# Run-time choice between the late-tile path and the general path of the attention and FFN kernel, from a flag computed on the mask

A Trainium2 kernel in raw Bass, reviewed for correctness before it was run.

## The reference

~~~python
import numpy as np
import jax
import jax.numpy as jnp
def _softmax(x, axis=-1):
    return jax.nn.softmax(x, axis=axis)
def _gelu(x):
    return jax.nn.gelu(x, approximate=True)
def _silu(x):
    return jax.nn.silu(x)
def _sigmoid(x):
    return jax.nn.sigmoid(x)
def _layernorm(x, axis=-1, eps=1e-05):
    m = jnp.mean(x, axis=axis, keepdims=True)
    v = jnp.var(x, axis=axis, keepdims=True)
    return (x - m) / jnp.sqrt(v + eps)
def _scatter_add(tgt, idx, src, axis=0):
    return tgt.at[idx].add(src)
def _segment_sum(src, seg, n):
    return jax.ops.segment_sum(src, seg, n)
kernel_name = 'mk_adaln_ffn_d1_seqx_r4_333706'
def setup_inputs(seed: int=0):
    np.random.seed(seed)
    _w = jnp.asarray
    def _rec_inputs():
        import jax
        import jax.numpy as jnp
        _rk = jax.random.key(seed)
        x = -0.0002928 + 1 * jax.random.normal(jax.random.fold_in(_rk, 1), (8, 512, 256), jnp.float32)
        _lenS = 512 - jax.random.randint(jax.random.fold_in(_rk, 7), (8,), 0, max(1, 512 // 4) + 1, jnp.int32)
        _lenS2 = 512 - jax.random.randint(jax.random.fold_in(_rk, 8), (8,), 0, max(1, 512 // 4) + 1, jnp.int32)
        fside_16xSxS_0 = -5.72187e-05 + 0.999849 * jax.random.normal(jax.random.fold_in(_rk, 11), (16, 512, 512), jnp.float32)
        cond_64 = -0.0265395 + 0.99382 * jax.random.normal(jax.random.fold_in(_rk, 13), (8, 64), jnp.float32)
        _validS = jnp.arange(512)[None, :] < _lenS[:, None]
        _validS2 = jnp.arange(512)[None, :] < _lenS2[:, None]
        _causal = jnp.tril(jnp.ones((512, 512), dtype=bool))
        mask_BxS_bk0 = jnp.logical_not(jnp.broadcast_to(_validS[:, :], (8, 512)))
        return (x, fside_16xSxS_0, cond_64, mask_BxS_bk0)
    x, fside_16xSxS_0, cond_64, mask_BxS_bk0 = _rec_inputs()
    def _L0_cond_setup():
        import jax, jax.numpy as jnp
        import numpy as np
        B, N, DIM, H, DH = (2, 512, 256, 16, 64)
        INNER = H * DH
        EPS = 1e-05
        def layernorm(x, g):
            mean = jnp.mean(x, axis=-1, keepdims=True)
            var = jnp.var(x, axis=-1, keepdims=True)
            return (x - mean) * jax.lax.rsqrt(var + EPS) * g
        key = jax.random.key(seed)
        ks = jax.random.split(key, 10)
        x = jax.random.normal(ks[0], (B, N, DIM), dtype=jnp.float32)
        attn_bias = jax.random.normal(ks[1], (H, N, N), dtype=jnp.float32)
        mask = jax.random.randint(ks[2], (B, N), 0, 2).astype(bool)
        g_in = jnp.ones((DIM,), dtype=jnp.float32)
        null_attn_bias = jax.random.normal(ks[3], (H,), dtype=jnp.float32)
        null_kv = jax.random.normal(ks[4], (2, DH), dtype=jnp.float32)
        Wq = jax.random.normal(ks[5], (DIM, INNER), dtype=jnp.float32) * 0.02
        Wkv = jax.random.normal(ks[6], (DIM, 2 * DH), dtype=jnp.float32) * 0.02
        Wo = jax.random.normal(ks[7], (INNER, DIM), dtype=jnp.float32) * 0.02
        g_out = jnp.ones((DIM,), dtype=jnp.float32)
        return {'x': x, 'attn_bias': attn_bias, 'mask': mask, 'g_in': g_in, 'null_attn_bias': null_attn_bias, 'null_kv': null_kv, 'Wq': Wq, 'Wkv': Wkv, 'Wo': Wo, 'g_out': g_out}
    _L0_cond_all = _L0_cond_setup()
    _L0_cond_in = {k: v for k, v in _L0_cond_all.items() if k in ('g_in', 'null_attn_bias', 'Wq', 'Wkv', 'Wo', 'g_out')}
    del _L0_cond_all
    def _L0_ffn_setup():
        import jax, jax.numpy as jnp
        import numpy as np
        key = jax.random.key(seed)
        ks = jax.random.split(key, 5)
        B, S, D_in, D_out, E, R = (4, 256, 256, 256, 8, 16)
        x = jax.random.normal(ks[0], (B, S, D_in), dtype=jnp.float32)
        weight = jax.random.normal(ks[1], (D_out, D_in), dtype=jnp.float32) / np.sqrt(D_in)
        gate_w = jax.random.normal(ks[2], (E, D_in), dtype=jnp.float32) / np.sqrt(D_in)
        lora_U = jax.random.normal(ks[3], (E, R, D_in), dtype=jnp.float32) / np.sqrt(D_in)
        lora_V = jax.random.normal(ks[4], (E, D_out, R), dtype=jnp.float32) / np.sqrt(R)
        return {'x': x, 'weight': weight, 'gate_w': gate_w, 'lora_U': lora_U, 'lora_V': lora_V}
    _L0_ffn_all = _L0_ffn_setup()
    _L0_ffn_in = {k: v for k, v in _L0_ffn_all.items() if k in ('weight', 'gate_w', 'lora_U', 'lora_V')}
    del _L0_ffn_all
    return {'x': x, 'fside_16xSxS_0': fside_16xSxS_0, 'cond_64': cond_64, 'mask_BxS_bk0': mask_BxS_bk0, 'L0_cond_g_in': _L0_cond_in['g_in'], 'L0_cond_null_attn_bias': _L0_cond_in['null_attn_bias'], 'L0_cond_Wq': _L0_cond_in['Wq'], 'L0_cond_Wkv': _L0_cond_in['Wkv'], 'L0_cond_Wo': _L0_cond_in['Wo'], 'L0_cond_g_out': _L0_cond_in['g_out'], 'L0_ffn_weight': _L0_ffn_in['weight'], 'L0_ffn_gate_w': _L0_ffn_in['gate_w'], 'L0_ffn_lora_U': _L0_ffn_in['lora_U'], 'L0_ffn_lora_V': _L0_ffn_in['lora_V']}
def reference(x, fside_16xSxS_0, cond_64, mask_BxS_bk0, L0_cond_g_in, L0_cond_null_attn_bias, L0_cond_Wq, L0_cond_Wkv, L0_cond_Wo, L0_cond_g_out, L0_ffn_weight, L0_ffn_gate_w, L0_ffn_lora_U, L0_ffn_lora_V):
    import jax
    import jax.numpy as jnp
    def _L0_cond_ref(x, attn_bias, mask, g_in, null_attn_bias, null_kv, Wq, Wkv, Wo, g_out):
        import jax, jax.numpy as jnp
        import numpy as np
        B, N, DIM, H, DH = (2, 512, 256, 16, 64)
        INNER = H * DH
        EPS = 1e-05
        def layernorm(x, g):
            mean = jnp.mean(x, axis=-1, keepdims=True)
            var = jnp.var(x, axis=-1, keepdims=True)
            return (x - mean) * jax.lax.rsqrt(var + EPS) * g
        b, n, _ = x.shape
        scale = DH ** (-0.5)
        xn = layernorm(x, g_in)
        q = (xn @ Wq).reshape(b, n, H, DH).transpose(0, 2, 1, 3) * scale
        kv = xn @ Wkv
        k, v = (kv[..., :DH], kv[..., DH:])
        nk = jnp.broadcast_to(null_kv[0], (b, 1, DH))
        nv = jnp.broadcast_to(null_kv[1], (b, 1, DH))
        k = jnp.concatenate([nk, k], axis=1)
        v = jnp.concatenate([nv, v], axis=1)
        sim = jnp.einsum('bhid,bjd->bhij', q, k)
        null_col = jnp.broadcast_to(null_attn_bias[:, None, None], (H, n, 1))
        bias = jnp.concatenate([null_col, attn_bias], axis=-1)
        sim = sim + bias
        neg = -jnp.finfo(sim.dtype).max
        j = n + 1
        causal_mask = jnp.triu(jnp.ones((n, j), dtype=bool), k=j - n + 1)
        sim = jnp.where(causal_mask, neg, sim)
        mask_p = jnp.pad(mask, ((0, 0), (1, 0)), constant_values=True)
        sim = jnp.where(mask_p[:, None, None, :], sim, neg)
        attn = jax.nn.softmax(sim, axis=-1)
        out = jnp.einsum('bhij,bjd->bhid', attn, v)
        out = out.transpose(0, 2, 1, 3).reshape(b, n, INNER)
        out = out @ Wo
        return layernorm(out, g_out)
    def _L0_ffn_ref(x, weight, gate_w, lora_U, lora_V):
        import jax, jax.numpy as jnp
        import numpy as np
        scaling = 1.0 / lora_U.shape[1]
        B, S, D_in = x.shape
        xt = x.reshape(-1, D_in)
        gate = jax.nn.softmax(xt @ gate_w.T, axis=-1)
        base = xt @ weight.T
        t = jnp.einsum('nh,erh->ner', xt, lora_U)
        lora = jnp.einsum('ne,eor,ner->no', gate, lora_V, t)
        out = base + scaling * lora
        return out.reshape(B, S, -1)
    x = x + _L0_ffn_ref(_L0_cond_ref(x, fside_16xSxS_0, mask_BxS_bk0, L0_cond_g_in, L0_cond_null_attn_bias, cond_64, L0_cond_Wq, L0_cond_Wkv, L0_cond_Wo, L0_cond_g_out), L0_ffn_weight, L0_ffn_gate_w, L0_ffn_lora_U, L0_ffn_lora_V)
    return x
_drawn_inputs = setup_inputs
def setup_inputs(seed=0):
    import zlib
    import numpy as np
    out = dict(_drawn_inputs(seed))
    spreads = {'L0_cond_g_in': (1.0, 0.2), 'L0_cond_g_out': (1.0, 0.2)}
    factors = {}
    for name, (base, spread) in spreads.items():
        noise = np.random.default_rng([zlib.crc32(name.encode()), seed]).standard_normal(out[name].shape)
        drawn = base * np.exp(spread * noise) if base else spread * noise
        out[name] = jnp.asarray(drawn.astype(out[name].dtype))
    for name, factor in factors.items():
        out[name] = (out[name] * factor).astype(out[name].dtype)
    return out
~~~

## The kernel before

This version passed the check below.

~~~python
from contextlib import ExitStack
import concourse.bass as bass
from concourse import mybir
ALU = mybir.AluOpType
ACT = mybir.ActivationFunctionType
AX = mybir.AxisListType
F32 = mybir.dt.float32
BF16 = mybir.dt.bfloat16
U8 = mybir.dt.uint8
I32 = mybir.dt.int32
P = 128
B, N, D = 8, 512, 256
H, DH = 16, 64
INNER = H * DH
DC = D // P
MC = INNER // P
QT = N // P
E, R = 8, 16
EPS = 1e-5
SCALE = DH ** -0.5
FAR = 1e30
FW = D + E * R + E
PART = 4
TAIL = ((0, "out"), (1, "norm"), (2, "ffn"), (2, "gate"), (3, "lora"), (3, "store"))
class Layout:
    def __init__(self, late):
        self.late = late
        self.rounds = 1 if late else B
        self.preps = 2 if late else 1
        self.tiles = PART * self.preps
        self.nk = [P if late else P * (t + 1) for t in range(self.tiles)]
        self.k0 = [P * (t % PART) if late else 0 for t in range(self.tiles)]
        self.units = []
        for t in range(self.tiles):
            per = {P: 4, 2 * P: 2}.get(self.nk[t], 1)
            self.units += [(t, h, per) for h in range(0, H, per)]
        self.nu = len(self.units)
        self.first_side = 1 if late else 0
        self.sides = self.tiles + self.first_side
        last = {}
        for u, (t, h, per) in enumerate(self.units):
            last[t, h // 8] = u + 3
        self.side = {}
        def put(step, piece):
            self.side.setdefault(step, []).append(piece)
        if late:
            for k, name in TAIL:
                put(k, (name, -1, 0))
        for t in range(self.tiles):
            for hf in range(2):
                put(last[t, hf] - 1, ("den", t, hf))
                put(last[t, hf], ("ctx", t, hf))
                put(last[t, hf] + 1, ("turn", t, hf))
            for k, name in TAIL:
                put(last[t, 1] + 2 + k, (name, t, 0))
        self.steps = max(self.side) + 1
        order = ["out", "norm", "ffn", "gate", "lora", "store", "den", "ctx", "turn"]
        for pieces in self.side.values():
            pieces.sort(key=lambda x: (x[1], order.index(x[0]), x[2]))
def attention_ffn(nc, x_d, bias_d, cond_d, mask_d, g_in_d, nb_d, wq_d, wkv_d, wo_d, g_out_d,
                  w_d, gate_d, u_d, v_d, out_d):
    ctx = ExitStack()
    with ctx:
        def sb(name, shape, dt=F32):
            return ctx.enter_context(nc.sbuf_tensor(name, shape, dt))
        def bank(name):
            return ctx.enter_context(nc.psum_tensor(name, [P, 512], F32))
        def sem(name):
            return ctx.enter_context(nc.semaphore(name))
        x_all = sb("x_all", [P, B, QT, D])
        ident = sb("ident", [P, P])
        wq = sb("wq", [P, DC, INNER])
        wkk = sb("wkk", [P, DC, P])
        wvn = sb("wvn", [P, DC, DH + H])
        wo = sb("wo", [P, MC, D])
        wcat = sb("wcat", [P, DC, FW])
        vcat = sb("vcat", [P, D])
        g_in = sb("g_in", [P, DC])
        g_out = sb("g_out", [P, DC])
        null_k = sb("null_k", [P, DH])
        null_v = sb("null_v", [P, DH])
        null_vt = sb("null_vt", [P, 1])
        null_ctx = sb("null_ctx", [P, P])
        null_bias = sb("null_bias", [P, H])
        y_null = sb("y_null", [P, D])
        pick = sb("pick", [P, P], BF16)
        mask_far = sb("mask_far", [P, B, N], BF16)
        xn = sb("xn", [P, PART, D])
        xn_t = sb("xn_t", [P, DC, N])
        q_all = sb("q_all", [P, MC, N])
        kt_all = sb("kt_all", [P, 2, N])
        v_all = sb("v_all", [P, 2, PART, DH])
        ns_all = sb("ns_all", [P, 2, PART, H])
        scores = sb("scores", [P, 3, 512])
        probs = sb("probs", [P, 3, 512])
        probs_t = sb("probs_t", [P, 2, 512])
        attn = sb("attn", [P, 2, 512])
        null_part = sb("null_part", [P, 2, 512])
        attn_t = sb("attn_t", [P, MC, P])
        xt = sb("xt", [P, D])
        xt_t = sb("xt_t", [P, DC, P])
        tg = sb("tg", [P, E * R])
        tg_t = sb("tg_t", [P, P])
        stat = sb("stat", [P, PART, 6])
        mv = sb("mv", [P, PART, 2])
        rstd = sb("rstd", [P, PART])
        half = sb("half", [P, PART])
        neg_max = sb("neg_max", [P, 2, H])
        sums = sb("sums", [P, 2, H])
        small = sb("small", [P, 5, 2, 8])
        ostat = sb("ostat", [P, 6])
        omv = sb("omv", [P, 2])
        orstd = sb("orstd", [P, 1])
        gate_s = sb("gate_s", [P, 4, E])
        big = sb("big", [P, H * P * (1 + 2 + 3 + 4)])
        starts = [0, H * P, 3 * H * P, 6 * H * P]
        bias_all = [big[:, s:s + H * P * (j + 1)].rearrange("p (h k) -> p h k", h=H)
                    for j, s in enumerate(starts)]
        o = [0]
        def carve(n):
            o[0] += n
            return big[:, o[0] - n:o[0]]
        bias_late = carve(H * P).rearrange("p (h k) -> p h k", h=H)
        q_late = carve(MC * N).rearrange("p (m n) -> p m n", m=MC)
        kt_late = carve(2 * N).rearrange("p (e n) -> p e n", e=2)
        w_raw = carve(2 * D).rearrange("p (o d) -> p o d", o=2)
        u_raw = carve(D)
        gate_raw = carve(D)
        v_raw = carve(2 * E * R).rearrange("p (o n) -> p o n", o=2)
        wkv_raw = carve(DC * P).rearrange("p (c n) -> p c n", c=DC)
        wqk = carve(DC * INNER).rearrange("p (c h e) -> p c h e", c=DC, h=H)
        mask_raw = carve(B * N // 4).bitcast(U8).rearrange("p (b n) -> p b n", b=B)
        s_bank = [bank("s_bank0"), bank("s_bank1")]
        t_bank = [bank("t_bank0"), bank("t_bank1")]
        c_bank = [bank("c_bank0"), bank("c_bank1")]
        x_bank = bank("x_bank")
        m_bank = bank("m_bank")
        q_banks = s_bank + t_bank
        NAMES = """x_late_in x_rest_in wq_in wkv_in small_in mask_in bias_in bias_in0 bias_in1 bias_in2 bias_in3 wo_in ffn_in
            ident_zero ident_ready consts_ready wq_scaled wkk_ready wqk_ready null_q_ready bias_neg
            bias_ready mask_ready ffn_ps0 ffn_ps1 wcat_ready vcat_ps vcat_ready null_ctx_ready
            stats_done mv_done var_done rstd_done xn_done xnt_ps xnt_dve xnt_act k_ps kt_done v_ps v_done
            q_ps q_act q_dve s_ps scores_done exp_done t_ps probs_t_done pv_done
            delta_done p0_done den_done rden_done p0n_done null_part_done attn_mul_done attn_done
            attn_t_ps attn_t_done o_ps ostat_done omv_done ovar_done orstd_done xt_done xtt_ps xtt_done
            f_ps gmax_done gexp_done grec_done gate_done tg_done tgt_ps tgt_done y_ps y_done rest_done
            stored wait_taken""".split()
        s = {n: sem(n) for n in NAMES}
        def at(r, per, n):
            return r * per + n
        def held(eng, r):
            if not isinstance(r, int):
                eng.sem_inc(s["wait_taken"], 1)
        def q_of(p):
            return q_late if p else q_all
        def kt_of(p):
            return kt_late if p else kt_all
        block = ctx.enter_context(nc.Block())
        def sp_setup(eng):
            eng.dma_start(x_all[:, :, QT - 1, :],
                          x_d[:, (QT - 1) * P:, :].rearrange("b p d -> p b d")).then_inc(s["x_late_in"], 16)
            eng.dma_start(wkv_raw, wkv_d.rearrange("(c p) n -> p c n", c=DC)).then_inc(s["wkv_in"], 16)
            eng.dma_start(wq[:, :, :], wq_d.rearrange("(c p) n -> p c n", c=DC)).then_inc(s["wq_in"], 16)
            eng.dma_start(bias_late, bias_d[:, (QT - 1) * P:, (QT - 1) * P:]
                          .rearrange("h p k -> p h k")).then_inc(s["bias_in"], 16)
            for b in range(B):
                eng.dma_start(x_all[:, b, 0:QT - 1, :],
                              x_d[b, 0:(QT - 1) * P, :].rearrange("(t p) d -> p t d", p=P)).then_inc(s["x_rest_in"], 16)
        def act_setup_dma(eng):
            with nc.allow_non_contiguous_dma("gains and the null value, one word a partition"):
                eng.dma_start(g_in[:, :], g_in_d.rearrange("(c p) -> p c", c=DC)).then_inc(s["small_in"], 16)
                eng.dma_start(g_out[:, :], g_out_d.rearrange("(c p) -> p c", c=DC)).then_inc(s["small_in"], 16)
                for e in range(2):
                    eng.dma_start(null_vt[e * DH:(e + 1) * DH, :], cond_d[1:2, :].rearrange("a p -> p a")).then_inc(s["small_in"], 16)
            eng.dma_start(null_k[:, :], cond_d[0:1, :].to_broadcast((P, DH))).then_inc(s["small_in"], 16)
            eng.dma_start(null_v[:, :], cond_d[1:2, :].to_broadcast((P, DH))).then_inc(s["small_in"], 16)
            eng.dma_start(null_bias[:, :], nb_d.rearrange("(a h) -> a h", a=1).to_broadcast((P, H))).then_inc(s["small_in"], 16)
            eng.dma_start(mask_raw.rearrange("p b n -> p (b n)"),
                          mask_d.rearrange("(a b) n -> a (b n)", a=1).to_broadcast((P, B * N))).then_inc(s["mask_in"], 16)
            eng.dma_start(w_raw, w_d.rearrange("(o p) d -> p o d", p=P)).then_inc(s["ffn_in"], 16)
            eng.dma_start(u_raw, u_d.rearrange("e r d -> (e r) d")).then_inc(s["ffn_in"], 16)
            eng.dma_start(gate_raw[0:E, :], gate_d).then_inc(s["ffn_in"], 16)
            for c in range(2):
                eng.dma_start(v_raw[:, c, :].rearrange("p (e r) -> p e r", e=E),
                              v_d[:, c * P:(c + 1) * P, :].rearrange("e p r -> p e r")).then_inc(s["ffn_in"], 16)
            eng.dma_start(wo[:, :, :], wo_d.rearrange("(m p) n -> p m n", m=MC)).then_inc(s["wo_in"], 16)
        SMALL = 7 * 16
        def pool_setup(eng):
            g = nc.gpsimd
            g.memset(ident[:, :], 0.0).then_inc(s["ident_zero"], 1)
            eng.wait_ge(s["ident_zero"], 1)
            g.affine_select(out=ident[:, :], in_=ident[:, :], compare_op=ALU.not_equal, fill=1.0, base=0,
                            pattern=[[-1, P]], channel_multiplier=1).then_inc(s["ident_ready"], 1)
            g.memset(pick[:, :], 0.0)
            g.memset(half[:, :], -0.5)
            g.memset(kt_all[:, :, :], 0.0)
            g.memset(kt_late, 0.0).then_inc(s["consts_ready"], 1)
            eng.wait_ge(s["consts_ready"], 1)
            g.memset(pick[0:1, :], 1.0).then_inc(s["consts_ready"], 1)
            eng.wait_ge(s["small_in"], SMALL)
            for c in range(DC):
                eng.wait_ge(s["wq_scaled"], c + 1)
                g.tensor_tensor(wqk[:, c, :, :], wq[:, c, :].rearrange("p (h e) -> p h e", h=H),
                                null_k[:, None, :].to_broadcast((P, H, DH)), ALU.mult).then_inc(s["wqk_ready"], 1)
            eng.wait_ge(s["bias_neg"], 1)
            g.affine_select(out=bias_late, in_=bias_late, compare_op=ALU.is_ge, fill=FAR, base=0,
                            pattern=[[0, H], [-1, P]], channel_multiplier=1).then_inc(s["bias_ready"], 1)
        def pool_general_bias(eng):
            for j in range(QT):
                eng.wait_ge(s["bias_neg"], 2 + j)
                own = bias_all[j][:, :, j * P:(j + 1) * P]
                nc.gpsimd.affine_select(out=own, in_=own, compare_op=ALU.is_ge, fill=FAR, base=0,
                                        pattern=[[0, H], [-1, P]], channel_multiplier=1).then_inc(s["bias_ready"], 1)
        def pool_round(eng, L, r):
            g = nc.gpsimd
            for p in range(L.preps):
                eng.wait_ge(s["var_done"], at(r, L.preps, p + 1))
                g.tensor_tensor(rstd[:, :], mv[:, :, 1], half[:, :], ALU.pow).then_inc(s["rstd_done"], 1)
            for n in range(L.steps):
                for name, t, hf in L.side.get(n, ()):
                    i = 2 * t + hf
                    if name == "den":
                        eng.wait_ge(s["p0n_done"], at(r, 2 * L.tiles, i + 1))
                        g.tensor_tensor(null_part[:, hf, :].rearrange("p (h e) -> p h e", h=8),
                                        small[:, 3, hf, :].unsqueeze(2).to_broadcast((P, 8, DH)),
                                        null_v[:, None, :].to_broadcast((P, 8, DH)), ALU.mult).then_inc(s["null_part_done"], 1)
                    if name == "ctx":
                        eng.wait_ge(s["null_part_done"], at(r, 2 * L.tiles, i + 1))
                        eng.wait_ge(s["attn_mul_done"], at(r, 2 * L.tiles, i + 1))
                        g.tensor_tensor(attn[:, hf, :], attn[:, hf, :], null_part[:, hf, :], ALU.add).then_inc(s["attn_done"], 1)
                    if name == "out":
                        k = t + L.first_side
                        eng.wait_ge(s["ovar_done"], at(r, L.sides, k + 1))
                        g.tensor_tensor(orstd[:, :], omv[:, 1:2], half[:, 0:1], ALU.pow).then_inc(s["orstd_done"], 1)
                    if name == "store" and t < 0:
                        eng.wait_ge(s["y_done"], 1)
                        eng.wait_ge(s["x_rest_in"], 16 * B)
                        for b in range(B):
                            part = x_all[:, b, 0:QT - 1, :]
                            g.tensor_tensor(part, part, y_null[:, None, :].to_broadcast((P, QT - 1, D)),
                                            ALU.add).then_inc(s["rest_done"], 1)
        def dve_setup(eng):
            v = nc.vector
            eng.wait_ge(s["small_in"], SMALL)
            eng.wait_ge(s["wkv_in"], 16)
            for c in range(DC):
                v.tensor_scalar(wkk[:, c, 0:DH], wkv_raw[:, c, 0:DH], g_in[:, c:c + 1], None, ALU.mult)
                v.tensor_scalar(wkk[:, c, DH:P], wkv_raw[:, c, 0:DH], g_in[:, c:c + 1], None, ALU.mult)
                last = v.tensor_scalar(wvn[:, c, 0:DH], wkv_raw[:, c, DH:P], g_in[:, c:c + 1], None, ALU.mult)
            last.then_inc(s["wkk_ready"], 1)
            eng.wait_ge(s["wq_in"], 16)
            for c in range(DC):
                v.tensor_scalar(wq[:, c, :], wq[:, c, :], g_in[:, c:c + 1], -SCALE, ALU.mult, ALU.mult).then_inc(s["wq_scaled"], 1)
            v.tensor_copy(null_ctx[:, :], null_vt[:, 0:1].to_broadcast((P, P))).then_inc(s["null_ctx_ready"], 1)
            eng.wait_ge(s["bias_in"], 16)
            v.tensor_scalar(bias_late, bias_late, -1.0, None, ALU.mult).then_inc(s["bias_neg"], 1)
            eng.wait_ge(s["mask_in"], 16)
            v.tensor_scalar(mask_far[:, :, (QT - 1) * P:], mask_raw[:, :, (QT - 1) * P:], -FAR, FAR, ALU.mult, ALU.add).then_inc(s["mask_ready"], 1)
            for c in range(DC):
                eng.wait_ge(s["wqk_ready"], c + 1)
                v.tensor_reduce(wvn[:, c, DH:DH + H], wqk[:, c, :, :], axis=AX.X, op=ALU.add).then_inc(s["null_q_ready"], 1)
            for c, bk in enumerate((x_bank, m_bank)):
                eng.wait_ge(s[f"ffn_ps{c}"], 1)
                v.tensor_scalar(wcat[:, c, :], bk[:, 0:FW], g_out[:, c:c + 1], None, ALU.mult).then_inc(s["wcat_ready"], 1)
            eng.wait_ge(s["vcat_ps"], 1)
            v.tensor_scalar(vcat[:, :], x_bank[:, 0:D], 1.0 / R, None, ALU.mult).then_inc(s["vcat_ready"], 1)
        def dve_general_setup(eng):
            v = nc.vector
            v.tensor_scalar(mask_far[:, :, 0:(QT - 1) * P], mask_raw[:, :, 0:(QT - 1) * P], -FAR, FAR, ALU.mult, ALU.add).then_inc(s["mask_ready"], 1)
            for j in range(QT):
                eng.wait_ge(s[f"bias_in{j}"], 16)
                v.tensor_scalar(bias_all[j], bias_all[j], -1.0, None, ALU.mult).then_inc(s["bias_neg"], 1)
        def dve_round(eng, L, r):
            v = nc.vector
            for p in range(L.preps):
                for j in range(PART):
                    t = PART * p + j
                    xin = x_all[:, t, QT - 1, :] if L.late else x_all[:, r, j, :]
                    if p:
                        eng.wait_ge(s["xn_done"], at(r, L.tiles, PART * p))
                    v.bn_stats(stat[:, j, :], xin).then_inc(s["stats_done"], 1)
                for j in range(PART):
                    eng.wait_ge(s["stats_done"], at(r, L.tiles, PART * p + j + 1))
                    held(eng, r)
                    v.bn_aggr(mv[:, j, :], stat[:, j, :]).then_inc(s["mv_done"], 1)
                eng.wait_ge(s["mv_done"], at(r, L.tiles, PART * p + PART))
                v.tensor_scalar(mv[:, :, 1], mv[:, :, 1], EPS, None, ALU.add).then_inc(s["var_done"], 1)
                eng.wait_ge(s["rstd_done"], at(r, L.preps, p + 1))
                if p:
                    eng.wait_ge(s["xnt_ps"], at(r, 2 * L.preps, 2 * p))
                for j in range(PART):
                    t = PART * p + j
                    xin = x_all[:, t, QT - 1, :] if L.late else x_all[:, r, j, :]
                    v.tensor_scalar(xn[:, j, :], xin, mv[:, j, 0:1], rstd[:, j:j + 1], ALU.subtract, ALU.mult).then_inc(s["xn_done"], 1)
                eng.wait_ge(s["xnt_ps"], at(r, 2 * L.preps, 2 * p + 1))
                v.tensor_copy(xn_t[:, 0, :], t_bank[0][:, :]).then_inc(s["xnt_dve"], 1)
                eng.wait_ge(s["v_ps"], at(r, L.preps, p + 1))
                both = c_bank[1][:, 0:PART * (DH + H)].rearrange("p (j n) -> p j n", j=PART)
                v.tensor_copy(v_all[:, p, :, :], both[:, :, 0:DH])
                v.tensor_tensor(ns_all[:, p, :, :], both[:, :, DH:], null_bias[:, None, :].to_broadcast((P, PART, H)),
                                ALU.subtract).then_inc(s["v_done"], 1)
                for m in range(1, MC, 2):
                    eng.wait_ge(s["q_ps"], at(r, MC * L.preps, MC * p + m + 1))
                    v.tensor_copy(q_of(p)[:, m, :], q_banks[m % 4][:, :]).then_inc(s["q_dve"], 1)
            def scores_of(u):
                t, h0, per = L.units[u]
                nk = L.nk[t]
                eng.wait_ge(s["s_ps"], at(r, L.nu, u + 1))
                if u >= 3:
                    eng.wait_ge(s["exp_done"], at(r, L.nu, u - 2))
                if u == 0:
                    eng.wait_ge(s["v_done"], at(r, L.preps, L.preps))
                    eng.wait_ge(s["bias_ready"], 1 if L.late else 1 + QT)
                held(eng, r)
                for i in range(per):
                    h = h0 + i
                    bias = bias_late[:, h, :] if L.late else bias_all[t][:, h, :]
                    last = v.tensor_tensor_reduce(
                        out=scores[:, u % 3, i * nk:(i + 1) * nk], in0=s_bank[u % 2][:, i * nk:(i + 1) * nk], in1=bias,
                        scale=1.0, scalar=ns_all[:, t // PART, t % PART, h:h + 1], op0=ALU.add, op1=ALU.min,
                        accum_out=neg_max[:, t % 2, h:h + 1])
                last.then_inc(s["scores_done"], 1)
            def probs_t_of(u):
                t, _, per = L.units[u]
                w = per * L.nk[t]
                eng.wait_ge(s["t_ps"], at(r, L.nu, u + 1))
                if u >= 2:
                    eng.wait_ge(s["pv_done"], at(r, L.nu, u - 1))
                v.tensor_copy(probs_t[:, u % 2, 0:w], t_bank[u % 2][:, 0:w]).then_inc(s["probs_t_done"], 1)
            last_unit = {(t, h // 8): u for u, (t, h, _) in enumerate(L.units)}
            for n in range(L.steps):
                if n < L.nu:
                    scores_of(n)
                if 2 <= n < L.nu + 2:
                    probs_t_of(n - 2)
                for name, t, hf in L.side.get(n, ()):
                    i, k = 2 * t + hf, t + L.first_side
                    hs = slice(8 * hf, 8 * hf + 8)
                    if name == "den":
                        eng.wait_ge(s["scores_done"], at(r, L.nu, last_unit[t, hf] + 1))
                        v.tensor_tensor(small[:, 0, hf, :], neg_max[:, t % 2, hs], ns_all[:, t // PART, t % PART, hs],
                                        ALU.subtract).then_inc(s["delta_done"], 1)
                        eng.wait_ge(s["p0_done"], at(r, 2 * L.tiles, i + 1))
                        eng.wait_ge(s["exp_done"], at(r, L.nu, last_unit[t, hf] + 1))
                        v.tensor_tensor(small[:, 2, hf, :], small[:, 1, hf, :], sums[:, t % 2, hs], ALU.add).then_inc(s["den_done"], 1)
                        eng.wait_ge(s["den_done"], at(r, 2 * L.tiles, i + 1))
                        v.reciprocal(small[:, 4, hf, :], small[:, 2, hf, :]).then_inc(s["rden_done"], 1)
                        eng.wait_ge(s["rden_done"], at(r, 2 * L.tiles, i + 1))
                        v.tensor_tensor(small[:, 3, hf, :], small[:, 1, hf, :], small[:, 4, hf, :], ALU.mult).then_inc(s["p0n_done"], 1)
                    if name == "ctx":
                        eng.wait_ge(s["pv_done"], at(r, L.nu, last_unit[t, hf] + 1))
                        if t:
                            eng.wait_ge(s["attn_t_ps"], at(r, 2 * L.tiles, i - 1))
                        v.tensor_tensor(attn[:, hf, :].rearrange("p (h e) -> p h e", h=8),
                                        c_bank[hf][:, :].rearrange("p (h e) -> p h e", h=8),
                                        small[:, 4, hf, :].unsqueeze(2).to_broadcast((P, 8, DH)), ALU.mult).then_inc(s["attn_mul_done"], 1)
                    if name == "out":
                        eng.wait_ge(s["o_ps"], at(r, L.sides, k + 1))
                        v.bn_stats(ostat[:, :], m_bank[:, 0:D]).then_inc(s["ostat_done"], 1)
                        eng.wait_ge(s["ostat_done"], at(r, L.sides, k + 1))
                        held(eng, r)
                        v.bn_aggr(omv[:, :], ostat[:, :]).then_inc(s["omv_done"], 1)
                        eng.wait_ge(s["omv_done"], at(r, L.sides, k + 1))
                        v.tensor_scalar(omv[:, 1:2], omv[:, 1:2], EPS, None, ALU.add).then_inc(s["ovar_done"], 1)
                    if name == "norm":
                        eng.wait_ge(s["orstd_done"], at(r, L.sides, k + 1))
                        v.tensor_scalar(xt[:, :], m_bank[:, 0:D], omv[:, 0:1], orstd[:, 0:1],
                                        ALU.subtract, ALU.mult).then_inc(s["xt_done"], 1)
                    if name == "gate":
                        eng.wait_ge(s["f_ps"], at(r, L.sides, k + 1))
                        v.tensor_reduce(gate_s[:, 0, 0:1], m_bank[:, D + E * R:FW], axis=AX.X, op=ALU.max,
                                        negate=True).then_inc(s["gmax_done"], 1)
                        eng.wait_ge(s["gexp_done"], at(r, L.sides, k + 1))
                        v.reciprocal(gate_s[:, 0, 2:3], gate_s[:, 0, 1:2]).then_inc(s["grec_done"], 1)
                        eng.wait_ge(s["grec_done"], at(r, L.sides, k + 1))
                        v.tensor_scalar(gate_s[:, 2, :], gate_s[:, 1, :], gate_s[:, 0, 2:3], None, ALU.mult).then_inc(s["gate_done"], 1)
                        eng.wait_ge(s["gate_done"], at(r, L.sides, k + 1))
                        v.tensor_tensor(tg[:, :].rearrange("p (e q) -> p e q", e=E),
                                        m_bank[:, D:D + E * R].rearrange("p (e q) -> p e q", e=E),
                                        gate_s[:, 2, :].unsqueeze(2).to_broadcast((P, E, R)), ALU.mult).then_inc(s["tg_done"], 1)
                    if name == "store":
                        eng.wait_ge(s["y_ps"], at(r, L.sides, k + 1))
                        if t < 0:
                            v.tensor_copy(y_null[:, :], m_bank[:, 0:D]).then_inc(s["y_done"], 1)
                        else:
                            row = x_all[:, t, QT - 1, :] if L.late else x_all[:, r, t, :]
                            v.tensor_tensor(row, m_bank[:, 0:D], row, ALU.add).then_inc(s["y_done"], 1)
        def act_round(eng, L, r):
            a = nc.scalar
            for p in range(L.preps):
                eng.wait_ge(s["xnt_ps"], at(r, 2 * L.preps, 2 * p + 2))
                a.activation(xn_t[:, 1, :], t_bank[1][:, :], ACT.Copy).then_inc(s["xnt_act"], 1)
                eng.wait_ge(s["k_ps"], at(r, L.preps, p + 1))
                a.activation(kt_of(p)[0:DH, 0, :], c_bank[0][0:DH, :], ACT.Copy)
                a.activation(kt_of(p)[DH:P, 1, :], c_bank[0][DH:P, :], ACT.Copy).then_inc(s["kt_done"], 1)
                for m in range(0, MC, 2):
                    eng.wait_ge(s["q_ps"], at(r, MC * L.preps, MC * p + m + 1))
                    a.activation(q_of(p)[:, m, :], q_banks[m % 4][:, :], ACT.Copy).then_inc(s["q_act"], 1)
            for n in range(L.steps):
                if n < L.nu:
                    t, h0, per = L.units[n]
                    nk = L.nk[t]
                    eng.wait_ge(s["scores_done"], at(r, L.nu, n + 1))
                    if n >= 3:
                        eng.wait_ge(s["t_ps"], at(r, L.nu, n - 2))
                    for i in range(per):
                        h = h0 + i
                        last = a.activation(probs[:, n % 3, i * nk:(i + 1) * nk], scores[:, n % 3, i * nk:(i + 1) * nk],
                                            ACT.Exp, bias=neg_max[:, t % 2, h:h + 1], scale=-1.0,
                                            accum_out=sums[:, t % 2, h:h + 1])
                    last.then_inc(s["exp_done"], 1)
                for name, t, hf in L.side.get(n, ()):
                    i, k = 2 * t + hf, t + L.first_side
                    if name == "den":
                        eng.wait_ge(s["delta_done"], at(r, 2 * L.tiles, i + 1))
                        a.activation(small[:, 1, hf, :], small[:, 0, hf, :], ACT.Exp).then_inc(s["p0_done"], 1)
                    if name == "turn":
                        eng.wait_ge(s["attn_t_ps"], at(r, 2 * L.tiles, i + 1))
                        a.activation(attn_t[:, 4 * hf:4 * hf + 4, :], x_bank[:, :].rearrange("p (m q) -> p m q", m=4),
                                     ACT.Copy).then_inc(s["attn_t_done"], 1)
                    if name == "norm":
                        eng.wait_ge(s["xtt_ps"], at(r, L.sides, k + 1))
                        a.activation(xt_t[:, :, :], x_bank[:, 0:D].rearrange("p (c q) -> p c q", c=DC), ACT.Copy).then_inc(s["xtt_done"], 1)
                    if name == "gate":
                        eng.wait_ge(s["gmax_done"], at(r, L.sides, k + 1))
                        a.activation(gate_s[:, 1, :], m_bank[:, D + E * R:FW], ACT.Exp, bias=gate_s[:, 0, 0:1],
                                     accum_out=gate_s[:, 0, 1:2]).then_inc(s["gexp_done"], 1)
                    if name == "lora":
                        eng.wait_ge(s["tgt_ps"], at(r, L.sides, k + 1))
                        a.activation(tg_t[:, :], x_bank[:, 0:P], ACT.Copy).then_inc(s["tgt_done"], 1)
        def pe_setup(eng):
            pe = nc.tensor
            eng.wait_ge(s["ident_ready"], 1)
            eng.wait_ge(s["ffn_in"], 16 * 5)
            for c, bk in enumerate((x_bank, m_bank)):
                cols = slice(c * P, (c + 1) * P)
                for o2 in range(2):
                    pe.transpose(bk[:, o2 * P:(o2 + 1) * P], w_raw[:, o2, cols], ident[:, :])
                pe.transpose(bk[:, D:D + P], u_raw[:, cols], ident[:, :])
                pe.transpose(bk[:, D + P:FW], gate_raw[0:E, cols], ident[0:E, 0:E]).then_inc(s[f"ffn_ps{c}"], 1)
            eng.wait_ge(s["wcat_ready"], 1)
            pe.transpose(x_bank[:, 0:P], v_raw[:, 0, :], ident[:, :])
            pe.transpose(x_bank[:, P:D], v_raw[:, 1, :], ident[:, :]).then_inc(s["vcat_ps"], 1)
        def pe_round(eng, L, r, first):
            pe = nc.tensor
            for p in range(L.preps):
                for c in range(DC):
                    if c == 0 and p:
                        eng.wait_ge(s["q_act"], at(r, 4 * L.preps, 4 * p))
                        eng.wait_ge(s["q_dve"], at(r, 4 * L.preps, 4 * p))
                    for j in range(PART):
                        if c == 0:
                            eng.wait_ge(s["xn_done"], at(r, L.tiles, PART * p + j + 1))
                        last = pe.transpose(t_bank[c][:, j * P:(j + 1) * P], xn[:, j, c * P:(c + 1) * P], ident[:, :])
                    last.then_inc(s["xnt_ps"], 1)
                eng.wait_ge(s["xnt_dve"], at(r, L.preps, p + 1))
                eng.wait_ge(s["xnt_act"], at(r, L.preps, p + 1))
                if first and p == 0:
                    eng.wait_ge(s["wkk_ready"], 1)
                for c in range(DC):
                    last = pe.matmul(c_bank[0][:, :], wkk[:, c, :], xn_t[:, c, :], start=(c == 0), stop=(c == DC - 1))
                last.then_inc(s["k_ps"], 1)
                if first and p == 0:
                    eng.wait_ge(s["null_q_ready"], DC)
                if p:
                    eng.wait_ge(s["v_done"], at(r, L.preps, p))
                for j in range(PART):
                    for c in range(DC):
                        last = pe.matmul(c_bank[1][:, j * (DH + H):(j + 1) * (DH + H)], xn_t[:, c, j * P:(j + 1) * P],
                                         wvn[:, c, :], start=(c == 0), stop=(c == DC - 1))
                last.then_inc(s["v_ps"], 1)
                for m in range(MC):
                    if m >= 4:
                        eng.wait_ge(s["q_dve" if m % 2 else "q_act"], at(r, 4 * L.preps, 4 * p + m // 2 - 1))
                    for c in range(DC):
                        last = pe.matmul(q_banks[m % 4][:, :], wq[:, c, m * P:(m + 1) * P], xn_t[:, c, :],
                                         start=(c == 0), stop=(c == DC - 1))
                    last.then_inc(s["q_ps"], 1)
            eng.wait_ge(s["q_act"], at(r, 4 * L.preps, 4 * L.preps))
            eng.wait_ge(s["q_dve"], at(r, 4 * L.preps, 4 * L.preps))
            eng.wait_ge(s["kt_done"], at(r, L.preps, L.preps))
            eng.wait_ge(s["v_done"], at(r, L.preps, L.preps))
            if first:
                eng.wait_ge(s["mask_ready"], 1 if L.late else 2)
                eng.wait_ge(s["consts_ready"], 2)
                eng.wait_ge(s["null_ctx_ready"], 1)
                eng.wait_ge(s["vcat_ready"], 1)
                eng.wait_ge(s["wcat_ready"], 2)
                eng.wait_ge(s["wo_in"], 16)
            last_unit = {(t, h // 8): u for u, (t, h, _) in enumerate(L.units)}
            for n in range(L.steps):
                if n < L.nu:
                    t, h0, per = L.units[n]
                    nk, k0, p, j = L.nk[t], L.k0[t], t // PART, t % PART
                    bk = s_bank[n % 2]
                    if n >= 2:
                        eng.wait_ge(s["scores_done"], at(r, L.nu, n - 1))
                    if L.late:
                        far = mask_far[:, t, (QT - 1) * P:]
                    else:
                        far = mask_far[:, r, 0:nk]
                    pe.matmul(bk[:, 0:per * nk], pick[:, :], far.unsqueeze(1).to_broadcast((P, per, nk)), start=True, stop=False)
                    if per == 1:
                        last = pe.matmul(bk[:, 0:nk], q_of(p)[:, h0 // 2, j * P:(j + 1) * P],
                                         kt_of(p)[:, h0 % 2, k0:k0 + nk], start=False, stop=True)
                    else:
                        for i in range(0, per, 2):
                            last = pe.matmul(bk[:, i * nk:(i + 2) * nk].rearrange("p (e k) -> p e k", e=2),
                                             q_of(p)[:, (h0 + i) // 2, j * P:(j + 1) * P],
                                             kt_of(p)[:, :, k0:k0 + nk], start=False, stop=(i == per - 2))
                    last.then_inc(s["s_ps"], 1)
                if 2 <= n < L.nu + 2:
                    u = n - 2
                    t, h0, per = L.units[u]
                    eng.wait_ge(s["exp_done"], at(r, L.nu, u + 1))
                    if u >= 2:
                        eng.wait_ge(s["probs_t_done"], at(r, L.nu, u - 1))
                    for i in range(per * L.nk[t] // P):
                        last = pe.transpose(t_bank[u % 2][:, i * P:(i + 1) * P], probs[:, u % 3, i * P:(i + 1) * P], ident[:, :])
                    last.then_inc(s["t_ps"], 1)
                if 3 <= n < L.nu + 3:
                    u = n - 3
                    t, h0, per = L.units[u]
                    nb = L.nk[t] // P
                    eng.wait_ge(s["probs_t_done"], at(r, L.nu, u + 1))
                    if h0 % 8 == 0 and t:
                        eng.wait_ge(s["attn_mul_done"], at(r, 2 * L.tiles, 2 * (t - 1) + h0 // 8 + 1))
                    for i in range(per):
                        h = h0 + i
                        for kb in range(nb):
                            last = pe.matmul(c_bank[h // 8][:, (h % 8) * DH:(h % 8 + 1) * DH],
                                             probs_t[:, u % 2, (i * nb + kb) * P:(i * nb + kb + 1) * P],
                                             v_all[:, t // PART, L.k0[t] // P + kb, :], start=(kb == 0), stop=(kb == nb - 1))
                    last.then_inc(s["pv_done"], 1)
                for name, t, hf in L.side.get(n, ()):
                    i, k = 2 * t + hf, t + L.first_side
                    if name == "turn":
                        eng.wait_ge(s["attn_done"], at(r, 2 * L.tiles, i + 1))
                        if i:
                            eng.wait_ge(s["attn_t_done"], at(r, 2 * L.tiles, i))
                        if k:
                            eng.wait_ge(s["xtt_done"], at(r, L.sides, x_reads(L, n, t, hf)[0]))
                            eng.wait_ge(s["tgt_done"], at(r, L.sides, x_reads(L, n, t, hf)[1]))
                        for m in range(4):
                            last = pe.transpose(x_bank[:, m * P:(m + 1) * P], attn[:, hf, m * P:(m + 1) * P], ident[:, :])
                        last.then_inc(s["attn_t_ps"], 1)
                    if name == "out":
                        if t >= 0:
                            eng.wait_ge(s["attn_t_done"], at(r, 2 * L.tiles, 2 * t + 2))
                        if k:
                            eng.wait_ge(s["y_done"], at(r, L.sides, k))
                        for m in range(MC):
                            last = pe.matmul(m_bank[:, 0:D], null_ctx[:, :] if t < 0 else attn_t[:, m, :], wo[:, m, :],
                                             start=(m == 0), stop=(m == MC - 1))
                        last.then_inc(s["o_ps"], 1)
                    if name == "norm":
                        eng.wait_ge(s["xt_done"], at(r, L.sides, k + 1))
                        free_x(eng, L, r, n, name, t, hf)
                        for c in range(DC):
                            last = pe.transpose(x_bank[:, c * P:(c + 1) * P], xt[:, c * P:(c + 1) * P], ident[:, :])
                        last.then_inc(s["xtt_ps"], 1)
                    if name == "ffn":
                        eng.wait_ge(s["xtt_done"], at(r, L.sides, k + 1))
                        for c in range(DC):
                            last = pe.matmul(m_bank[:, 0:FW], xt_t[:, c, :], wcat[:, c, :], start=(c == 0), stop=(c == DC - 1))
                        last.then_inc(s["f_ps"], 1)
                    if name == "lora":
                        eng.wait_ge(s["tg_done"], at(r, L.sides, k + 1))
                        free_x(eng, L, r, n, name, t, hf)
                        pe.transpose(x_bank[:, 0:P], tg[:, :], ident[:, :]).then_inc(s["tgt_ps"], 1)
                        eng.wait_ge(s["tgt_done"], at(r, L.sides, k + 1))
                        pe.matmul(m_bank[:, 0:D], tg_t[:, :], vcat[:, :], start=False, stop=True,
                                  skip_group_check=True).then_inc(s["y_ps"], 1)
        def uses_of_x(L, n, piece):
            seen = {"turn": 0, "norm": 0, "lora": 0}
            for m in range(n + 1):
                for q in L.side.get(m, ()):
                    if m == n and q == piece:
                        return seen
                    if q[0] in seen:
                        seen[q[0]] += 1
            return seen
        def free_x(eng, L, r, n, name, t, hf):
            seen = uses_of_x(L, n, (name, t, hf))
            if seen["turn"]:
                eng.wait_ge(s["attn_t_done"], at(r, 2 * L.tiles, seen["turn"]))
            if seen["norm"]:
                eng.wait_ge(s["xtt_done"], at(r, L.sides, seen["norm"]))
            if seen["lora"]:
                eng.wait_ge(s["tgt_done"], at(r, L.sides, seen["lora"]))
        def x_reads(L, n, t, hf):
            seen = uses_of_x(L, n, ("turn", t, hf))
            return seen["norm"], seen["lora"]
        LATE, ALL = Layout(True), Layout(False)
        USE = "all"
        def sp_general_bias(eng):
            eng.wait_ge(s["bias_ready"], 1)
            eng.wait_ge(s["vcat_ready"], 1)
            eng.wait_ge(s["null_q_ready"], DC)
            eng.wait_ge(s["mask_ready"], 2)
            eng.wait_ge(s["consts_ready"], 2)
            for j in range(QT):
                eng.dma_start(bias_all[j], bias_d[:, j * P:(j + 1) * P, 0:(j + 1) * P]
                              .rearrange("h p k -> p h k")).then_inc(s[f"bias_in{j}"], 16)
        def sp_round(eng, L, r):
            for t in range(-L.first_side, L.tiles):
                if t < 0:
                    continue
                eng.wait_ge(s["y_done"], at(r, L.sides, t + L.first_side + 1))
                if L.late:
                    eng.dma_start(out_d[t, (QT - 1) * P:, :], x_all[:, t, QT - 1, :]).then_inc(s["stored"], 16)
                else:
                    eng.dma_start(out_d[r, t * P:(t + 1) * P, :] if isinstance(r, int) else
                                  out_d[bass.ds(r, 1), t * P:(t + 1) * P, :].rearrange("a p d -> (a p) d"),
                                  x_all[:, r, t, :]).then_inc(s["stored"], 16)
        def all_rounds(eng, body):
            if USE == "late":
                body(LATE, 0, True)
            else:
                body(ALL, 0, True)
                with eng.Fori(1, B) as r:
                    body(ALL, r, False)
        @block.sync
        def _(sp):
            sp_setup(sp)
            if USE == "all":
                sp_general_bias(sp)
            all_rounds(sp, lambda L, r, first: sp_round(sp, L, r))
            sp.wait_ge(s["stored"], 16 * (2 * B if USE == "late" else B * QT))
        @block.gpsimd
        def _(pool):
            pool_setup(pool)
            if USE == "all":
                pool_general_bias(pool)
            all_rounds(pool, lambda L, r, first: pool_round(pool, L, r))
        @block.scalar
        def _(act):
            act_setup_dma(act)
            if USE == "all":
                pass
            all_rounds(act, lambda L, r, first: act_round(act, L, r))
            if USE == "late":
                for b in range(B):
                    act.wait_ge(s["rest_done"], b + 1)
                    act.dma_start(out_d[b, 0:(QT - 1) * P, :].rearrange("(t p) d -> p t d", p=P),
                                  x_all[:, b, 0:QT - 1, :]).then_inc(s["stored"], 16)
        @block.vector
        def _(dve):
            dve_setup(dve)
            dve.wait_ge(s["x_late_in"], 16)
            if USE == "all":
                dve.wait_ge(s["x_rest_in"], 16 * B)
                dve_general_setup(dve)
            all_rounds(dve, lambda L, r, first: dve_round(dve, L, r))
        @block.tensor
        def _(pe):
            pe_setup(pe)
            all_rounds(pe, lambda L, r, first: pe_round(pe, L, r, first))
_INS = ["x", "fside_16xSxS_0", "cond_64", "mask_BxS_bk0", "L0_cond_g_in", "L0_cond_null_attn_bias", "L0_cond_Wq",
        "L0_cond_Wkv", "L0_cond_Wo", "L0_cond_g_out", "L0_ffn_weight", "L0_ffn_gate_w", "L0_ffn_lora_U",
        "L0_ffn_lora_V"]
def kernel(**inputs):
    import numpy as np
    import concourse.bacc as bacc
    from concourse import mybir as mb
    from concourse.bass_utils import run_bass_kernel_spmd
    nc = bacc.Bacc("TRN2", target_bir_lowering=False, num_devices=1)
    arrays, args = {}, []
    for name in _INS:
        a = np.ascontiguousarray(inputs[name])
        arrays[f"in_{name}"] = a
        args.append(nc.dram_tensor(f"in_{name}", a.shape, mb.dt.from_np(a.dtype), kind="ExternalInput").ap())
    args.append(nc.dram_tensor("out", (B, N, D), mb.dt.float32, kind="ExternalOutput").ap())
    attention_ffn(nc, *args)
    r = run_bass_kernel_spmd(nc, [arrays], core_ids=[0])
    return r.results[0]["out"]
~~~

## The change

The kernel already holds two layouts: a general one over all query tiles, and a short one for masks whose first 384 columns keep no key. In the short one, only the last query tile of each batch needs attention, and every earlier row gets one common null-key result. The change reduces the mask to a 0/1 flag on the Vector engine, loads the flag into a register on each engine, and branches there with If/Else. The late path's bulk store on the ACT queue gets its own semaphore, so that each queue waits for its own stores.

~~~diff
--- before.py
+++ after.py
@@ -110,8 +110,10 @@
         small = sb("small", [P, 5, 2, 8])
         ostat = sb("ostat", [P, 6])
         omv = sb("omv", [P, 2])
         orstd = sb("orstd", [P, 1])
+        flag_f = sb("flag_f", [P, 1])
+        flag = sb("flag", [P, 1], I32)
         gate_s = sb("gate_s", [P, 4, E])
         big = sb("big", [P, H * P * (1 + 2 + 3 + 4)])
         starts = [0, H * P, 3 * H * P, 6 * H * P]
         bias_all = [big[:, s:s + H * P * (j + 1)].rearrange("p (h k) -> p h k", h=H)
@@ -128,9 +130,11 @@
         gate_raw = carve(D)
         v_raw = carve(2 * E * R).rearrange("p (o n) -> p o n", o=2)
         wkv_raw = carve(DC * P).rearrange("p (c n) -> p c n", c=DC)
         wqk = carve(DC * INNER).rearrange("p (c h e) -> p c h e", c=DC, h=H)
-        mask_raw = carve(B * N // 4).bitcast(U8).rearrange("p (b n) -> p b n", b=B)
+        mask_room = carve(B * N // 4)
+        mask_raw = mask_room.bitcast(U8).rearrange("p (b n) -> p b n", b=B)
+        mask_words = mask_room.bitcast(I32).rearrange("p (b n) -> p b n", b=B)
         s_bank = [bank("s_bank0"), bank("s_bank1")]
         t_bank = [bank("t_bank0"), bank("t_bank1")]
         c_bank = [bank("c_bank0"), bank("c_bank1")]
         x_bank = bank("x_bank")
@@ -143,9 +147,9 @@
             q_ps q_act q_dve s_ps scores_done exp_done t_ps probs_t_done pv_done
             delta_done p0_done den_done rden_done p0n_done null_part_done attn_mul_done attn_done
             attn_t_ps attn_t_done o_ps ostat_done omv_done ovar_done orstd_done xt_done xtt_ps xtt_done
             f_ps gmax_done gexp_done grec_done gate_done tg_done tgt_ps tgt_done y_ps y_done rest_done
-            stored wait_taken""".split()
+            stored rest_stored wait_taken flag_max flag_ready""".split()
         s = {n: sem(n) for n in NAMES}
         def at(r, per, n):
             return r * per + n
         def held(eng, r):
@@ -254,8 +258,11 @@
             v.tensor_copy(null_ctx[:, :], null_vt[:, 0:1].to_broadcast((P, P))).then_inc(s["null_ctx_ready"], 1)
             eng.wait_ge(s["bias_in"], 16)
             v.tensor_scalar(bias_late, bias_late, -1.0, None, ALU.mult).then_inc(s["bias_neg"], 1)
             eng.wait_ge(s["mask_in"], 16)
+            v.tensor_reduce(flag_f[0:1, :], mask_words[0:1, :, 0:(QT - 1) * P // 4], axis=AX.XY, op=ALU.max).then_inc(s["flag_max"], 1)
+            eng.wait_ge(s["flag_max"], 1)
+            v.tensor_scalar(flag[0:1, :], flag_f[0:1, :], 1.0, None, ALU.min).then_inc(s["flag_ready"], 1)
             v.tensor_scalar(mask_far[:, :, (QT - 1) * P:], mask_raw[:, :, (QT - 1) * P:], -FAR, FAR, ALU.mult, ALU.add).then_inc(s["mask_ready"], 1)
             for c in range(DC):
                 eng.wait_ge(s["wqk_ready"], c + 1)
                 v.tensor_reduce(wvn[:, c, DH:DH + H], wqk[:, c, :, :], axis=AX.X, op=ALU.add).then_inc(s["null_q_ready"], 1)
@@ -591,9 +598,14 @@
         def x_reads(L, n, t, hf):
             seen = uses_of_x(L, n, ("turn", t, hf))
             return seen["norm"], seen["lora"]
         LATE, ALL = Layout(True), Layout(False)
-        USE = "all"
+        def act_late_store(eng):
+            for b in range(B):
+                eng.wait_ge(s["rest_done"], b + 1)
+                eng.dma_start(out_d[b, 0:(QT - 1) * P, :].rearrange("(t p) d -> p t d", p=P),
+                              x_all[:, b, 0:QT - 1, :]).then_inc(s["rest_stored"], 16)
+            eng.wait_ge(s["rest_stored"], 16 * B)
         def sp_general_bias(eng):
             eng.wait_ge(s["bias_ready"], 1)
             eng.wait_ge(s["vcat_ready"], 1)
             eng.wait_ge(s["null_q_ready"], DC)
@@ -612,51 +624,45 @@
                 else:
                     eng.dma_start(out_d[r, t * P:(t + 1) * P, :] if isinstance(r, int) else
                                   out_d[bass.ds(r, 1), t * P:(t + 1) * P, :].rearrange("a p d -> (a p) d"),
                                   x_all[:, r, t, :]).then_inc(s["stored"], 16)
-        def all_rounds(eng, body):
-            if USE == "late":
+        def paths(eng, late, general, body, finish=lambda L: None):
+            eng.wait_ge(s["flag_ready"], 1)
+            early = eng.value_load(flag[0:1, 0:1], min_val=0, max_val=1)
+            with eng.If(early == 0):
                 body(LATE, 0, True)
-            else:
+                late()
+                finish(LATE)
+            with eng.Else():
+                general()
                 body(ALL, 0, True)
                 with eng.Fori(1, B) as r:
                     body(ALL, r, False)
+                finish(ALL)
+        def nothing():
+            pass
         @block.sync
         def _(sp):
             sp_setup(sp)
-            if USE == "all":
-                sp_general_bias(sp)
-            all_rounds(sp, lambda L, r, first: sp_round(sp, L, r))
-            sp.wait_ge(s["stored"], 16 * (2 * B if USE == "late" else B * QT))
+            paths(sp, nothing, lambda: sp_general_bias(sp), lambda L, r, first: sp_round(sp, L, r),
+                  lambda L: sp.wait_ge(s["stored"], 16 * (B if L.late else B * QT)))
         @block.gpsimd
         def _(pool):
             pool_setup(pool)
-            if USE == "all":
-                pool_general_bias(pool)
-            all_rounds(pool, lambda L, r, first: pool_round(pool, L, r))
+            paths(pool, nothing, lambda: pool_general_bias(pool), lambda L, r, first: pool_round(pool, L, r))
         @block.scalar
         def _(act):
             act_setup_dma(act)
-            if USE == "all":
-                pass
-            all_rounds(act, lambda L, r, first: act_round(act, L, r))
-            if USE == "late":
-                for b in range(B):
-                    act.wait_ge(s["rest_done"], b + 1)
-                    act.dma_start(out_d[b, 0:(QT - 1) * P, :].rearrange("(t p) d -> p t d", p=P),
-                                  x_all[:, b, 0:QT - 1, :]).then_inc(s["stored"], 16)
+            paths(act, lambda: act_late_store(act), nothing, lambda L, r, first: act_round(act, L, r))
         @block.vector
         def _(dve):
             dve_setup(dve)
             dve.wait_ge(s["x_late_in"], 16)
-            if USE == "all":
-                dve.wait_ge(s["x_rest_in"], 16 * B)
-                dve_general_setup(dve)
-            all_rounds(dve, lambda L, r, first: dve_round(dve, L, r))
+            paths(dve, nothing, lambda: dve_general_setup(dve), lambda L, r, first: dve_round(dve, L, r))
         @block.tensor
         def _(pe):
             pe_setup(pe)
-            all_rounds(pe, lambda L, r, first: pe_round(pe, L, r, first))
+            paths(pe, nothing, nothing, lambda L, r, first: pe_round(pe, L, r, first))
 _INS = ["x", "fside_16xSxS_0", "cond_64", "mask_BxS_bk0", "L0_cond_g_in", "L0_cond_null_attn_bias", "L0_cond_Wq",
         "L0_cond_Wkv", "L0_cond_Wo", "L0_cond_g_out", "L0_ffn_weight", "L0_ffn_gate_w", "L0_ffn_lora_U",
         "L0_ffn_lora_V"]
 def kernel(**inputs):
~~~

## The check

The check is the build for the chip, then a run in the instruction-level simulator with its race detector on. The run must end, and the outputs must be finite and agree with the reference within bounds. The ways it can end:

A. it passes
B. a data race: two accesses to the same memory (SBUF, PSUM or DRAM) that nothing orders, a PSUM bank conflict among them
C. a semaphore race: a wait that different increments can meet, or an increment or clear that is not ordered with a wait and can change what the wait sees
D. deadlock or hang: instructions wait on each other for ever, whether the build finds the cycle, the simulator stops, or the run times out
E. NaN or inf turns up in an output or on the way
F. wrong values: finite, but they differ from the reference by more than the check allows
G. a read of memory that was never written or still holds another tile's data, or an access out of bounds
H. the build refuses the kernel: no space, an operand or instruction that the hardware rules do not allow, or a check of the builder such as low-precision accumulation
I. the chip stops the program with an error

## The review, before the run

**Which branch runs.** Lengths are 512 minus 0..128, so padding starts at column 384 or later. `mask_words[0:1, :, 0:(QT - 1) * P // 4]` covers words 0..95 of each 128-word row, which are columns 0..383. All are zero, so the flag is 0 and LATE runs.

**Flag.** `mask_words` and `mask_raw` view one carve and are read after `mask_in` reaches 16. The VectorE page says integers are converted to fp32 and are exact only below 2^24. The word 0x01010101 exceeds that, but `ALU.min` with 1.0 still gives 1. The same-engine read of `flag_f` is guarded by `flag_max`. Every engine's `value_load` follows `wait_ge(s["flag_ready"], 1)`, which has one increment. The flag is made in `dve_setup` before any wait on Pool or PE results, so no cycle forms.

**LATE counts.** There are 8 tiles, 32 units of 4 heads, 9 tails and 2 preps.
- Prep 1 reuses `t_bank` and the q banks only after `q_act` and `q_dve` reach 4. It reuses `c_bank[1]` after `v_done` reaches 1. It rewrites `xn` after `xnt_ps` reaches 2.
- The ACT read of `c_bank[0]` precedes the fourth `q_act` in ACT order, so the second k matmul is ordered after it.
- `kt_late` is zeroed by Pool before Pool's `rstd`, which leads through DVE and PE to the ACT copies.
- `q_late`, `kt_late`, the raw weights and the mask end at word 11776 of 20480 in `big`, without overlap.

**LATE steps.** The null tail sits at steps 0..3. Tile t has den/ctx/turn at 4t+3 to 4t+7 and its tail at 4t+8 to 4t+11.
- `x_bank`: `turn` has k of at least 1 and waits for earlier norm, lora and turn reads. `free_x` does the same for norm and lora.
- `m_bank`: `out` waits `y_done` at k, and tile t has k = t+1, so tile -1 is counted.
- `small[3]` for half 1 of tile 7 (step 33) is safe: `t_ps` 31 at step 32 follows PE's turn(6,1) at step 31, which waited `attn_done`.
- `attn`, `probs`, `probs_t`, `scores` and `sums` have reuse waits that hold at 4 units per tile.
- No wait cycle appears: pieces are sorted identically on each engine.

**PSUM accumulation.** Four heads per bank with one `pick` matmul as `start=True` is the shape ALL already used for tile 0. The PSUM page says a non-first matmul adds where the written bits are set, which fits the lora matmul on `m_bank[:, 0:D]`.

**Stores.** SP issues 8 stores and waits `stored` at 128. ACT issues 8 after `rest_done` and waits `rest_stored` at 128. Rows 0..383 and 384..511 are both covered and disjoint. Pool waits for all of `x_rest_in` before adding `y_null`.

**Build.** SBUF adds eight bytes of payload to about 211.9 kB, under the limit of about 208 KiB even with padding. There are 84 semaphores against the 256 on the core, of which some are reserved. `value_load`, `If` and `Else` on all five engines are new here and cannot be confirmed from the code.

**Least trusted place.** The old vector block had `dve.wait_ge(s["x_rest_in"], 16 * B)` before the general setup. The new one does not, and `dve_general_setup` does not wait either. In Else, `bn_stats` on `x_all[:, r, j, :]` for j below 3 has no wait on `x_rest_in`, which counts those loads. `bias_in{j}` counts other DMAs, issued later on SP's queue. With this input Else is built but not executed, so a dynamic race detector does not meet it.

**Numerics.** Masked scores near 1e30 or 2e30 become exp of a huge negative number, which is 0. The null key keeps the denominator positive. Early rows see only the null key, so one `y_null` serves all of them, as in the reference.

Chances: A 0.80, B 0.06, C 0.02, D 0.03, E 0.01, F 0.02, G 0.01, H 0.04, I 0.01.

Forecast: A

## The result

The version passed the check.

## Why

No tool message names the branch that ran, so the inputs have to settle it. `_lenS` is 512 minus 0 to 128, so every True in the mask sits at column 384 or later. `mask_words[0:1, :, 0:(QT - 1) * P // 4]` covers 96 words of 128 per batch, columns 0 to 383. The flag is 0 and LATE is the branch that runs. The version before ran only ALL (`USE = "all"`), so its pass says nothing about LATE's own waits.

**The flag.** `flag_max` orders the reduction before the `ALU.min`. Every engine passes `eng.wait_ge(s["flag_ready"], 1)` before its `value_load`, so all five read one finished word. A mask word of 0x01010101 would be rounded in fp32, but the clamp to 1.0 still gives 1. Dropping the wait would let an engine read an unwritten word.

**No cycle around the branch.** ACT issues the mask load in `act_setup_dma`, ahead of its flag wait. The DVE makes the flag in `dve_setup`, before its waits on `wqk_ready` and `ffn_ps0`. Had ACT waited for the flag before issuing that load, ACT would hold the load that the DVE needs in order to make the flag, and both would stand still (not run).

**Prep 1 reuse.** PE transposes into `t_bank` again only after `q_act` and `q_dve` reach 4. The DVE rewrites `xn` after `xnt_ps` reaches 2. PE's prep 0 reads of `xn_t` precede the prep 1 transposes in PE order, so `xnt_ps` of 3 and 4 cover the rewrite of `xn_t`.

**`m_bank`.** Tile t has k = t + 1 because the null tail counts as the first side. `out` waits for `y_done` at k, which covers the stores of tiles -1 to t-1. Without `first_side` in k, the wait would be one short and PE could overwrite the FFN output that the DVE is still reading.

**`small[3]`.** The DVE writes half 1 of tile 7 at step 33, while Pool's last reader is half 1 of tile 6. PE's turn of (6, 1) is at step 31 and waits for `attn_done`, which Pool raises after that read. PE's transposes of unit 30 follow at step 32 and bring `t_ps` to 31. The DVE waits for that count in `probs_t_of(30)`, before its own step 33.

**Stores.** SP issues 8 stores and waits for `stored` at 128. ACT issues 8 and waits for `rest_stored` at 128. If ACT had kept raising `stored`, SP's wait for 128 could have been met by a mix of both queues' increments (not run). Pool adds `y_null` only after `x_rest_in` reaches 16 * 8, and ACT stores batch b only after `rest_done` reaches b + 1.

**Values.** Keys 0 to 383 are masked for every batch, so rows 0 to 383 see only the null key and share one `y_null`. The last tile needs only keys 384 to 511, which are those in `bias_late` and at `k0`.

**What stays open.** The Else branch is built but, with these inputs, not run. The DVE no longer has `dve.wait_ge(s["x_rest_in"], 16 * B)`, and no wait on `x_rest_in` replaces it on the general path. There the order of `bn_stats` on `x_all[:, r, j, :]` for j below 3 after the loads rests on the waits on `bias_in{j}`, which count later loads on SP's queue. This pass does not show that order for a mask with a kept key before column 384. The result also does not separate LATE's waits: it shows that this run met no fault with all of them in place, not that each is needed.

## On a chip

No run on a chip is shown, so the five register loads and branches, and LATE's timing, are untried there. For a mask that takes the general path, the order of the DVE's reads after the x loads rests on the later bias loads on SP's queue: the Trainium skill's page "DMA: Bandwidth & Descriptors" says that a DMA's increment lands only after every earlier write from that SDMA engine, and both kinds of load, 128 partitions wide, use all 16 engines. That no wait on `x_rest_in` is left there rests on the code.

## The review in hindsight

The forecast was right. Two steps decided it: deriving from `_lenS` that the flag is 0, which makes the LATE layout, which the version before did not run, the one under test, and then counting LATE's steps, such as `t_ps` 31 against turn(6,1) for `small[3]`. Finding the dropped `x_rest_in` wait and still not forecasting a race was sound, because that wait belonged to a branch that the input does not take.

Two closures were thinner than the rest. "No wait cycle appears: pieces are sorted identically on each engine" gives a helpful property, not a proof. One step shows what was owed: at step 4t+5, for t from 1 to 7, the pieces are norm of t-1, then den of (t, 1), then turn of (t, 0). PE's norm waits for `xt_done`, which the DVE raises in the first of its side pieces at that step, before its den; the DVE's norm waits only for Pool's `orstd_done`, raised from a piece one step earlier.

The SBUF total of about 211.9 kB is correct and leaves about 1,000 bytes, but "even with padding" was not worked out from any stated padding rule. The build settled that point.

## What to carry to other kernels

When a change puts two existing paths behind a run-time flag, work out from the input generator which path the check will run; a pass covers that path, and the other is only built. For each wait that the change deletes, ask which path relied on it and find the line that replaces it there. Check that the flag's producer needs nothing that an engine issues only after its own flag wait. When stores are split over two queues, give each queue its own semaphore and count each total separately.
